# A change to a kernel

A Trainium2 kernel in raw Bass. Each change is traced through the code before it is run; then its result is given, and at the end why.

## The kernel

This version passes the check below. Parts that the changes do not touch are left out, as marked.

~~~python
from contextlib import ExitStack
import concourse.bass as bass
from concourse import mybir
ALU = mybir.AluOpType
ACT = mybir.ActivationFunctionType
AX = mybir.AxisListType
F32 = mybir.dt.float32
BF16 = mybir.dt.bfloat16
I32 = mybir.dt.int32
P = 128
EPS = 1e-5
ROUND = float(2 ** 23)
LOWEST = -1e38
def macaron_kernel(nc, t_in, out):
    x_in = t_in["L0_attn_x"]
    NB, T, D = x_in.shape
    assert D == P and T % P == 0
    J = T // P
    NT = NB * J
    E, _, F2 = t_in["L0_ffn_gate_up_proj"].shape
    FM = F2 // 2
    FC = FM // P
    FS = t_in["L0_ffn_w_gate"].shape[0]
    SC = FS // P
    CF = t_in["L0_attn_cwk"].shape[1]
    CC = CF // P
    NBLK = NT + E - 1
    WMIX = ("k", "v", "r")
    KD = 2
    ctx = ExitStack()
    with ctx:
        def sb(name, shape, dt=F32):
            return ctx.enter_context(nc.sbuf_tensor(name, shape, dt))
        def sem(name):
            return ctx.enter_context(nc.semaphore(name))
        bank = [ctx.enter_context(nc.psum_tensor(f"bank{i}", [P, 512], F32)) for i in range(8)]
        slots_dram = nc.dram_tensor("slots_dram", [NBLK * P, D], F32, kind="Internal").ap()
        moe_dram = nc.dram_tensor("moe_dram", [NBLK * P, D], F32, kind="Internal").ap()
        ROW = F2 + FC * D
# ... lines 40 to 55 left out
        cwv = sb("cwv", [P, CC, D])
        VEC = ["ln1_g", "ln1_b", "ln2_g", "ln2_b", "tm_mix_k", "tm_mix_v", "tm_mix_r",
# ... lines 58 to 64 left out
        before = sb("before", [P, P], BF16)
# ... lines 66 to 72 left out
        X = sb("X", [P, NT, D])
# ... lines 74 to 92 left out
        steps = sb("steps", [P, E, NT])
# ... lines 94 to 103 left out
        NXB = 4
# ... lines 105 to 110 left out
        def tiles(ap, b):
            return ap[:, J * b:J * b + J, :]
        def flat(ap, b):
            return ap[:, J * b:J * b + J, :].rearrange("p t d -> p (t d)")
        def two(name, shape):
            return [sb(f"{name}{i}", shape) for i in range(2)]
        a_stats = two("a_stats", [P, J, 6])
        a_mv = two("a_mv", [P, J, 2])
        a_veps = two("a_veps", [P, 2 * J])
        a_rstd = two("a_rstd", [P, 2 * J])
        h1 = [tiles(xn, i) for i in range(2)]
        a_in = [tiles(xn, 2 + i) for i in range(2)]
        x2 = [xnT[:, i, :].rearrange("p (t d) -> p t d", d=D) for i in range(2)]
        h2 = [xnT[:, 2 + i, :].rearrange("p (t d) -> p t d", d=D) for i in range(2)]
        dh = sg
        kk = [zero_rows[:, 0:T], zero_rows[:, T:2 * T], act[0], act[1]]
        h1T = two("h1T", [P, T + 1])
# ... lines 128 to 130 left out
        d_out = two("d_out", [P, T])
        d_neg = two("d_neg", [P, T])
        d_pos = d_out
        e2b, e1b, e2, e1 = d_now, d_old, d_neg, d_pos
# ... lines 135 to 137 left out
        num_new = two("num_new", [P, T])
# ... lines 139 to 146 left out
        h2T = two("h2T", [P, T + 1])
        mix_k = two("mix_k", [P, T])
        mix_r = two("mix_r", [P, T])
        th_rr = two("th_rr", [P, T])
# ... lines 151 to 192 left out
        s_yb = sem("s_yb")
        s_yst = [sem(f"s_yst{i}") for i in range(NXB)]
        s_yg = [sem(f"s_yg{b}") for b in range(NB)]
        s_x1 = sem("s_x1")
        s_out = sem("s_out")
        ATT = ["a_stats", "a_mv", "a_veps", "a_rstd", "a_norm", "h1Tp", "h1T", "k", "v", "r", "th_r", "peak",
               "d_now", "d_out", "d_old", "d_neg", "d_pos", "e2b", "e1b", "e2", "e1", "kv", "aa", "bb",
               "num_new", "num_old", "den_old", "den", "num", "rden", "wkv", "rw", "wo", "x2", "c_stats",
               "c_mv", "c_veps", "c_rstd", "h2", "h2Tp", "h2T", "dh", "mix_k", "mix_r", "cwk", "pos_kk",
               "kk_d", "kk_g", "rr", "th_rr", "cwv", "x12", "rcv", "x_att"]
        sa = {n: sem("s_" + n + "_a") for n in ATT}
        s_edge = sem("s_edge")
        s_omix = sem("s_omix")
# ... lines 206 to 246 left out
            def load_block(n, i):
                sp.dma_start(xb[n % NXB][:, :], slots_dram[bass.ts(i, P), :]).then_inc(s_xb[n % NXB], 16)
# ... lines 249 to 270 left out
        def _(g):
# ... lines 272 to 300 left out
            def scatter(v):
# ... lines 302 to 304 left out
                for b in range(NB):
                    g.wait_ge(s_xs, v * NB + b + 1)
                    for t in range(J * b, J * b + J):
                        g.indirect_dma_start(
                            out=slots_dram, out_offset=bass.IndirectOffsetOnAxis(ap=slot[:, t:t + 1], axis=0),
                            in_=xs[:, t, :], in_offset=None).then_inc(s_scat, 16)
            def gather(v):
                for k in range(NXB):
# ... lines 313 to 318 left out
            def rwkv():
                def rstd_in(b):
                    i, n = b % 2, b + 1
                    g.wait_ge(sa["a_mv"], n)
                    g.tensor_scalar(a_veps[i][:, 0:J], a_mv[i][:, :, 1], EPS, None, ALU.add)
                    g.tensor_scalar(a_veps[i][:, J:2 * J], a_mv[i][:, :, 1], 1.0 + EPS, EPS * EPS,
                                    ALU.mult, ALU.add).then_inc(sa["a_veps"], 1)
                    g.wait_ge(sa["a_veps"], n)
                    if b >= 2:
                        g.wait_ge(sa["a_norm"], b - 1)
                    g.tensor_tensor(a_rstd[i][:, :], a_veps[i][:, :], half_neg[:, 0:2 * J], ALU.pow
                                    ).then_inc(sa["a_rstd"], 1)
                def rstd_mid(b):
                    i, n = b % 2, b + 1
                    g.wait_ge(sa["c_mv"], n)
                    g.tensor_scalar(c_veps[i][:, :], c_mv[i][:, :, 1], EPS, None, ALU.add
                                    ).then_inc(sa["c_veps"], 1)
                    g.wait_ge(sa["c_veps"], n)
                    if b >= 2:
                        g.wait_ge(sa["h2"], b - 1)
                    g.tensor_tensor(c_rstd[i][:, :], c_veps[i][:, :], half_neg[:, 0:J], ALU.pow
                                    ).then_inc(sa["c_rstd"], 1)
                def differences(b):
                    i, n = b % 2, b + 1
                    g.wait_ge(sa["peak"], n)
                    if b >= 2:
                        g.wait_ge(sa["aa"], b - 1)
                    g.tensor_tensor(d_old[i][:, :], peak[i][:, 0:T], peak[i][:, 1:T + 1], ALU.subtract
                                    ).then_inc(sa["d_old"], 1)
                    g.wait_ge(sa["d_out"], n)
                    if b >= 2:
                        g.wait_ge(sa["num_new"], b - 1)
                    g.tensor_scalar(d_neg[i][:, :], d_out[i][:, :], 0.0, None, ALU.min
                                    ).then_inc(sa["d_neg"], 1)
                    g.wait_ge(sa["d_neg"], n)
                    g.tensor_tensor(d_pos[i][:, :], d_out[i][:, :], d_neg[i][:, :], ALU.subtract
                                    ).then_inc(sa["d_pos"], 1)
                def change(b):
                    i, n = b % 2, b + 1
                    g.wait_ge(sa["h2T"], n)
                    if b >= 2:
                        g.wait_ge(sa["mix_r"], b - 1)
                    g.tensor_tensor(dh[i][:, :], h2T[i][:, 1:T + 1], h2T[i][:, 0:T], ALU.subtract
                                    ).then_inc(sa["dh"], 1)
                def old_parts(b):
                    i, n = b % 2, b + 1
                    g.wait_ge(sa["e1"], n)
                    g.wait_ge(sa["aa"], n)
                    if b >= 2:
                        g.wait_ge(sa["num"], b - 1)
                    g.tensor_tensor(num_old[i][:, :], e1[i][:, :], aa[i][:, 0:T], ALU.mult
                                    ).then_inc(sa["num_old"], 1)
                    g.wait_ge(sa["bb"], n)
                    if b >= 2:
                        g.wait_ge(sa["wkv"], b - 1)
                    g.tensor_tensor(den_old[i][:, :], e1[i][:, :], bb[i][:, 0:T], ALU.mult
                                    ).then_inc(sa["den_old"], 1)
                    g.wait_ge(sa["den_old"], n)
                    g.wait_ge(sa["e2"], n)
                    g.tensor_tensor(den_old[i][:, :], den_old[i][:, :], e2[i][:, :], ALU.add
                                    ).then_inc(sa["den"], 1)
                def squares(b):
                    n = b + 1
                    for c in range(CC - KD, CC):
                        g.wait_ge(sa["pos_kk"], CC * b + c + 1)
                        g.tensor_tensor(kk[c][:, :], kk[c][:, :], kk[c][:, :], ALU.mult
                                        ).then_inc(sa["kk_g"], 1)
                def two_inputs(b):
                    i, n = b % 2, b + 1
                    g.wait_ge(sa["x2"], n)
                    g.tensor_tensor(flat(X, b), flat(X, b), x2[i][:, :, :].rearrange("p t d -> p (t d)"),
                                    ALU.add).then_inc(sa["x12"], 1)
                for b in range(NB + 1):
                    if b < NB:
                        rstd_in(b)
                    if b:
                        rstd_mid(b - 1)
                    if b < NB:
                        differences(b)
                    if b:
                        change(b - 1)
                        two_inputs(b - 1)
                        squares(b - 1)
                    if b < NB:
                        old_parts(b)
            for i in range(2):
                g.memset(h1T[i][:, 0:1], 0.0)
                g.memset(h2T[i][:, 0:1], 0.0)
# ... lines 407 to 418 left out
        def _(a):
# ... lines 420 to 424 left out
            def ffn_front(v):
                for b in range(NB):
                    a.wait_ge(s_xnTp, v * NB + b + 1)
                    a.copy(xnT[:, b, :], bank[b % 2][:, :]).then_inc(s_xnT, 1)
                a.wait_ge(s_best, v + 1)
                a.activation(th_score[:, :], best[:, :], ACT.Tanh, scale=0.5).then_inc(s_thsc, 1)
                for b in range(NB):
                    if b == 0:
                        a.wait_ge(s_score, v + 1)
                    if v:
                        a.wait_ge(s_x1, NB * v)
                    for t in range(J * b, J * b + J):
                        i = a.activation(xs[:, t, :], xn[:, t, :], ACT.Copy, scale=score[:, t:t + 1])
                    i.then_inc(s_xs, 1)
                for b in range(NB):
                    for c in range(SC):
                        n = (v * NB + b) * SC + c
                        a.wait_ge(s_sgu, n + 1)
                        if n >= SC:
                            a.wait_ge(s_sact, n + 1 - SC)
                        a.activation(sg[c][:, :], bank[2 + 2 * c][:, :], ACT.Silu).then_inc(s_ssilu, 1)
            def moe(v):
                def silu(i, k):
                    n = v * NBLK + i
                    a.wait_ge(s_mgu, n + 1)
                    a.activation(mg[k % 2][:, :], bank[2 + k % 2][:, 0:FM], ACT.Silu).then_inc(s_mg, 1)
                def turn(i, k):
                    n = v * NBLK + i
                    a.wait_ge(s_maTp, n + 1)
                    a.copy(maT[k % 2][:, :, :].rearrange("p c f -> p (c f)"),
                           bank[4 + k % 2][:, 0:FM]).then_inc(s_maT, 1)
# ... lines 456 to 460 left out
                LAG = 3
# ... lines 462 to 480 left out
            def rwkv():
                def exp_row(b, name, out_, in_, scale=1.0, bias=0.0):
                    a.activation(out_[b % 2][:, :], in_[b % 2][:, :], ACT.Exp, scale=scale, bias=bias
                                 ).then_inc(sa[name], 1)
                def turned_in(b):
                    i, n = b % 2, b + 1
                    a.wait_ge(sa["h1Tp"], n)
                    if b == 0:
                        a.wait_ge(s_watt, 16 * (len(VEC) + 7))
                        a.wait_ge(s_edge, 1)
                    if b >= 2:
                        a.wait_ge(sa["r"], b - 1)
                    a.activation(h1T[i][:, 1:T + 1], bank[0][:, :], ACT.Identity,
                                 scale=vec["ln1_g"][:, 0:1], bias=vec["ln1_b"][:, 0:1]
                                 ).then_inc(sa["h1T"], 1)
                def turned_mid(b):
                    i, n = b % 2, b + 1
                    a.wait_ge(sa["h2Tp"], n)
                    if b >= 2:
                        a.wait_ge(sa["mix_r"], b - 1)
                    a.activation(h2T[i][:, 1:T + 1], bank[5][:, :], ACT.Identity,
                                 scale=vec["ln2_g"][:, 0:1], bias=vec["ln2_b"][:, 0:1]
                                 ).then_inc(sa["h2T"], 1)
                def state_exps(b):
                    n = b + 1
                    a.wait_ge(sa["d_now"], n)
                    if b >= 2:
                        a.wait_ge(sa["bb"], b - 1)
                    exp_row(b, "e2b", e2b, d_now)
                    a.wait_ge(sa["d_old"], n)
                    if b == 0:
                        a.wait_ge(s_prep, 1)
                    exp_row(b, "e1b", e1b, d_old, bias=decay[:, 0:1])
                def out_exps(b):
                    n = b + 1
                    a.wait_ge(sa["d_pos"], n)
                    if b >= 2:
                        a.wait_ge(sa["den"], b - 1)
                        a.wait_ge(sa["num_new"], b - 1)
                    exp_row(b, "e2", e2, d_neg)
                    exp_row(b, "e1", e1, d_pos, scale=-1.0)
                    a.wait_ge(sa["r"], n)
                    if b >= 2:
                        a.wait_ge(sa["rw"], b - 1)
                    a.activation(th_r[b % 2][:, :], bank[3][:, :], ACT.Tanh, scale=0.5
                                 ).then_inc(sa["th_r"], 1)
                def relus(b):
                    for c in range(CC):
                        a.wait_ge(sa["cwk"], CC * b + c + 1)
                        if b >= 1:
                            a.wait_ge(sa["cwv"], b)
                        a.activation(kk[c][:, :], bank[6 + c % 2][:, :], ACT.Relu
                                     ).then_inc(sa["pos_kk"], 1)
                def gate(b):
                    a.wait_ge(sa["rr"], b + 1)
                    if b >= 2:
                        a.wait_ge(sa["rcv"], b - 1)
                    a.activation(th_rr[b % 2][:, :], bank[4][:, :], ACT.Tanh, scale=0.5
                                 ).then_inc(sa["th_rr"], 1)
                for b in range(NB + 1):
                    if b < NB:
                        turned_in(b)
                    if b:
                        turned_mid(b - 1)
                    if b < NB:
                        state_exps(b)
                        out_exps(b)
                    if b:
                        relus(b - 1)
                        gate(b - 1)
            ffn_front(0)
            moe(0)
            a.wait_ge(s_watt, 16 * (len(VEC) + 7))
# ... lines 554 to 558 left out
        def _(d):
            def norm_ffn(v, b):
# ... lines 561 to 563 left out
                else:
                    d.wait_ge(sa["x_att"], b + 1)
                for t in range(J * b, J * b + J):
                    i = d.bn_stats(stats[:, t, :], X[:, t, :])
# ... lines 568 to 648 left out
            def moe(v):
                def xT(i, k):
                    n = v * NBLK + i
                    d.wait_ge(s_xbTp, n + 1)
                    d.tensor_copy(xbT[k % 2][:, :], bank[k % 2][:, 0:P]
                                  ).then_inc(s_xbT, 1)
                def gate(i, k):
                    n = v * NBLK + i
                    d.wait_ge(s_mg, n + 1)
                    d.tensor_tensor(ma[k % 2][:, :], mg[k % 2][:, :], bank[2 + k % 2][:, FM:2 * FM],
                                    ALU.mult).then_inc(s_ma, 1)
                def y(i, k):
                    n = v * NBLK + i
                    d.wait_ge(s_my, n + 1)
                    if n >= NXB:
                        d.wait_ge(s_yst[k % NXB], 16 * (n // NXB))
                    d.tensor_scalar(yb[k % NXB][:, :], bank[6 + k % 2][:, 0:P], 0.5,
                                    None, ALU.mult).then_inc(s_yb, 1)
                o = v * NBLK
                def slot(i):
                    if i + 2 < NBLK:
                        xT(i + 2, o + i + 2)
                    if 0 <= i < NBLK:
                        gate(i, o + i)
                    if i >= 2:
                        y(i - 2, o + i - 2)
                first = NXB + 2
                loops = (NBLK - 2 - first) // NXB
                for i in range(-2, first):
                    slot(i)
                with d.Fori(0, loops) as r:
                    for k in range(NXB):
                        i = r * NXB + (first + k)
                        n = o + first + k
                        xT(i + 2, n + 2)
                        gate(i, n)
                        d.wait_ge(s_my, i + (o - 1))
                        d.wait_ge(s_yst[(n - 2) % NXB], r * 16 + 16 * ((n - 2) // NXB))
                        d.tensor_scalar(yb[(n - 2) % NXB][:, :], bank[6 + n % 2][:, 0:P], 0.5,
                                        None, ALU.mult).then_inc(s_yb, 1)
                for i in range(first + loops * NXB, NBLK + 2):
                    slot(i)
            def ffn(v):
                for b in range(NB):
                    norm_ffn(v, b)
                    if b:
                        scale_ffn(v, b - 1)
                scale_ffn(v, NB - 1)
                route(v)
                shared(v)
                moe(v)
            def add_moe(v):
                for b in range(NB):
                    d.wait_ge(s_yg[b], 16 * J * (v + 1))
                    d.tensor_tensor(flat(X, b), flat(X, b), flat(yg, b), ALU.add).then_inc(s_x1, 1)
            def prepare():
                d.wait_ge(s_watt, 16 * (len(VEC) + 7))
                for j, m in enumerate(WMIX):
                    i = d.tensor_scalar(one_minus[:, j:j + 1], vec["tm_mix_" + m][:, :], -1.0, 1.0,
                                        ALU.mult, ALU.add)
                i.then_inc(s_omix, 1)
                d.wait_ge(s_omix, 1)
                for j, m in enumerate(WMIX):
                    d.tensor_scalar(w_now[m][:, :], w_tm[m][:, :], vec["tm_mix_" + m][:, 0:1], None, ALU.mult)
                    i = d.tensor_scalar(w_prev[m][:, :], w_tm[m][:, :], one_minus[:, j:j + 1], None, ALU.mult)
                i.then_inc(s_wmix, 1)
            def prepare_decay():
                d.wait_ge(s_dexp, 1)
                d.tensor_scalar(decay[:, :], decay_exp[:, :], -1.0, None, ALU.mult).then_inc(s_prep, 1)
                d.wait_ge(s_prep, 1)
                d.tensor_copy(decay_row[:, :], decay[:, 0:1].to_broadcast([P, T])).then_inc(s_prep, 1)
                d.wait_ge(s_prep, 2)
            def rwkv():
                def wait(name, n):
                    if n > 0:
                        d.wait_ge(sa[name], n)
                def inputs(b):
                    i, n = b % 2, b + 1
                    d.wait_ge(s_yg[b], 16 * J)
                    d.tensor_tensor(flat(X, b), flat(X, b), flat(yg, b), ALU.add).then_inc(s_x1, 1)
                    d.wait_ge(s_x1, n)
                    for j in range(J):
                        m = d.bn_stats(a_stats[i][:, j, :], X[:, J * b + j, :])
                    m.then_inc(sa["a_stats"], 1)
                    d.wait_ge(sa["a_stats"], n)
                    wait("a_veps", b - 1)
                    for j in range(J):
                        m = d.bn_aggr(a_mv[i][:, j, :], a_stats[i][:, j, :])
                    m.then_inc(sa["a_mv"], 1)
                def mid(b):
                    i, n = b % 2, b + 1
                    d.wait_ge(sa["wo"], n)
                    wait("x12", b - 1)
                    d.scalar_tensor_tensor(out=x2[i][:, :, :].rearrange("p t d -> p (t d)"),
                                           in0=bank[4][:, :], scalar=0.5,
                                           in1=a_in[i][:, :, :].rearrange("p t d -> p (t d)"),
                                           op0=ALU.mult, op1=ALU.add).then_inc(sa["x2"], 1)
                    d.wait_ge(sa["x2"], n)
                    for j in range(J):
                        m = d.bn_stats(c_stats[i][:, j, :], x2[i][:, j, :])
                    m.then_inc(sa["c_stats"], 1)
                    d.wait_ge(sa["c_stats"], n)
                    wait("c_veps", b - 1)
                    for j in range(J):
                        m = d.bn_aggr(c_mv[i][:, j, :], c_stats[i][:, j, :])
                    m.then_inc(sa["c_mv"], 1)
                def norm_in(b):
                    i, n = b % 2, b + 1
                    d.wait_ge(sa["a_rstd"], n)
                    wait("h1Tp", b - 1)
                    for j in range(J):
                        d.tensor_scalar(h1[i][:, j, :], X[:, J * b + j, :], a_mv[i][:, j, 0:1],
                                        a_rstd[i][:, J + j:J + j + 1], ALU.subtract, ALU.mult)
                        m = d.tensor_scalar(a_in[i][:, j, :], X[:, J * b + j, :], a_mv[i][:, j, 0:1],
                                            a_rstd[i][:, j:j + 1], ALU.subtract, ALU.mult)
                    m.then_inc(sa["a_norm"], 1)
                def norm_mid(b):
                    i, n = b % 2, b + 1
                    d.wait_ge(sa["c_rstd"], n)
                    wait("h2Tp", b - 1)
                    for j in range(J):
                        m = d.tensor_scalar(h2[i][:, j, :], x2[i][:, j, :], c_mv[i][:, j, 0:1],
                                            c_rstd[i][:, j:j + 1], ALU.subtract, ALU.mult)
                    m.then_inc(sa["h2"], 1)
                def peaks(b):
                    i, n = b % 2, b + 1
                    d.wait_ge(sa["k"], n)
                    if b == 0:
                        prepare_decay()
                        d.wait_ge(s_edge, 1)
                    wait("d_old", b - 1)
                    d.tensor_tensor_scan(peak[i][:, 1:T + 1], decay_row[:, :], bank[1][:, :], LOWEST,
                                         ALU.add, ALU.max).then_inc(sa["peak"], 1)
                    d.wait_ge(sa["peak"], n)
                    d.tensor_tensor(d_now[i][:, :], bank[1][:, :], peak[i][:, 1:T + 1], ALU.subtract
                                    ).then_inc(sa["d_now"], 1)
                    wait("den_old", b - 1)
                    d.scalar_tensor_tensor(out=d_out[i][:, :], in0=bank[1][:, :],
                                           scalar=vec["time_first"][:, 0:1], in1=peak[i][:, 0:T],
                                           op0=ALU.add, op1=ALU.subtract).then_inc(sa["d_out"], 1)
                def mixes(b):
                    i, n = b % 2, b + 1
                    d.wait_ge(sa["dh"], n)
                    wait("cwk", CC * (b - 1))
                    d.scalar_tensor_tensor(out=mix_k[i][:, :], in0=dh[i][:, :],
                                           scalar=vec["cm_mix_k"][:, 0:1], in1=h2T[i][:, 0:T],
                                           op0=ALU.mult, op1=ALU.add).then_inc(sa["mix_k"], 1)
                    wait("rr", b - 1)
                    d.scalar_tensor_tensor(out=mix_r[i][:, :], in0=dh[i][:, :],
                                           scalar=vec["cm_mix_r"][:, 0:1], in1=h2T[i][:, 0:T],
                                           op0=ALU.mult, op1=ALU.add).then_inc(sa["mix_r"], 1)
                def states(b):
                    i, n = b % 2, b + 1
                    d.wait_ge(sa["e2b"], n)
                    d.wait_ge(sa["v"], n)
                    d.tensor_tensor(kv[i][:, :], e2b[i][:, :], bank[2][:, :], ALU.mult
                                    ).then_inc(sa["kv"], 1)
                    d.wait_ge(sa["e1b"], n)
                    wait("den", b - 1)
                    d.tensor_tensor_scan(bb[i][:, 1:T + 1], e1b[i][:, :], e2b[i][:, :], 0.0,
                                         ALU.mult, ALU.add).then_inc(sa["bb"], 1)
                    d.wait_ge(sa["kv"], n)
                    wait("num_old", b - 1)
                    d.tensor_tensor_scan(aa[i][:, 1:T + 1], e1b[i][:, :], kv[i][:, :], 0.0,
                                         ALU.mult, ALU.add).then_inc(sa["aa"], 1)
                    d.wait_ge(sa["e2"], n)
                    wait("wo", b - 1)
                    d.tensor_tensor(num_new[i][:, :], e2[i][:, :], bank[2][:, :], ALU.mult
                                    ).then_inc(sa["num_new"], 1)
                def squares(b):
                    for c in range(KD):
                        d.wait_ge(sa["pos_kk"], CC * b + c + 1)
                        d.tensor_tensor(kk[c][:, :], kk[c][:, :], kk[c][:, :], ALU.mult
                                        ).then_inc(sa["kk_d"], 1)
                def divide(b):
                    i, n = b % 2, b + 1
                    d.wait_ge(sa["num_old"], n)
                    d.wait_ge(sa["num_new"], n)
                    d.tensor_tensor(num_new[i][:, :], num_new[i][:, :], num_old[i][:, :], ALU.add
                                    ).then_inc(sa["num"], 1)
                    d.wait_ge(sa["den"], n)
                    d.reciprocal(den_old[i][:, :], den_old[i][:, :]).then_inc(sa["rden"], 1)
                    d.wait_ge(sa["rden"], n)
                    d.tensor_tensor(num_new[i][:, :], num_new[i][:, :], den_old[i][:, :], ALU.mult
                                    ).then_inc(sa["wkv"], 1)
                    d.wait_ge(sa["wkv"], n)
                    d.wait_ge(sa["th_r"], n)
                    d.scalar_tensor_tensor(out=rw[i][:, :], in0=th_r[i][:, :], scalar=1.0,
                                           in1=num_new[i][:, :], op0=ALU.add, op1=ALU.mult
                                           ).then_inc(sa["rw"], 1)
                def outputs(b):
                    i, n = b % 2, b + 1
                    d.wait_ge(sa["th_rr"], n)
                    d.wait_ge(sa["cwv"], n)
                    d.scalar_tensor_tensor(out=th_rr[i][:, :], in0=th_rr[i][:, :], scalar=1.0,
                                           in1=bank[5][:, :], op0=ALU.add, op1=ALU.mult
                                           ).then_inc(sa["rcv"], 1)
                    d.wait_ge(sa["rcv"], n)
                    d.wait_ge(sa["x12"], n)
                    d.scalar_tensor_tensor(out=flat(X, b), in0=th_rr[i][:, :], scalar=0.5,
                                           in1=flat(X, b), op0=ALU.mult, op1=ALU.add
                                           ).then_inc(sa["x_att"], 1)
                for b in range(NB + 1):
                    if b < NB:
                        inputs(b)
                    if b:
                        mid(b - 1)
                    if b < NB:
                        norm_in(b)
                    if b:
                        norm_mid(b - 1)
                    if b < NB:
                        peaks(b)
                    if b:
                        mixes(b - 1)
                    if b < NB:
                        states(b)
                    if b:
                        squares(b - 1)
                    if b < NB:
                        divide(b)
                    if b:
                        outputs(b - 1)
            ffn(0)
            prepare()
            rwkv()
# ... lines 875 to 877 left out
        def _(t):
# ... lines 879 to 885 left out
            def front(v):
                def turn(b):
                    t.wait_ge(s_xn, v * NB + b + 1)
                    if v * NB + b >= 2:
                        t.wait_ge(s_xnT, v * NB + b - 1)
                    for j in range(J):
                        m = t.transpose(bank[b % 2][:, j * P:j * P + P], xn[:, J * b + j, :], ident[:, :])
                    m.then_inc(s_xnTp, 1)
# ... lines 894 to 941 left out
            def moe(v):
                o = v * NBLK
                def turn_x(n, landed):
                    t.wait_ge(s_xb[n % NXB], landed)
                    t.transpose(bank[n % 2][:, 0:P], xb[n % NXB][:, :], ident[:, :]).then_inc(s_xbTp, 1)
                def gate_up_block(n, i, row):
                    t.wait_ge(s_xbT, i + (o + 1))
                    t.matmul(bank[2 + n % 2][:, :], xbT[n % 2][:, :], experts[:, bass.ds(row, F2)],
                             start=True, stop=True).then_inc(s_mgu, 1)
                def turn_a(n, i):
                    t.wait_ge(s_ma, i + (o + 1))
                    for c in range(FC):
                        m = t.transpose(bank[4 + n % 2][:, c * P:c * P + P], ma[n % 2][:, c * P:c * P + P],
                                        ident[:, :])
                    m.then_inc(s_maTp, 1)
                def down_block(n, i, row):
                    t.wait_ge(s_maT, i + (o + 1))
                    for c in range(FC):
                        m = t.matmul(bank[6 + n % 2][:, 0:P], maT[n % 2][:, c, :],
                                     experts[:, bass.ds(row + (F2 + c * D), D)],
                                     start=(c == 0), stop=(c == FC - 1))
                    m.then_inc(s_my, 1)
                def rows(i, n):
                    _, values = nc.values_load_multi_w_load_instructions(
                        block_row[0:1, bass.ds(i, n)], engines=[mybir.EngineType.PE],
                        min_val=0, max_val=(E - 1) * ROW,
                        skip_runtime_bounds_check_because="VectorE counted at most E - 1 experts")
                    return values
                def slot(i):
                    if i + 2 < NBLK:
                        turn_x(o + i + 2, 16 * ((o + i + 2) // NXB + 1))
                    if 0 <= i + 1 < NBLK:
                        gate_up_block(o + i + 1, i + 1, rows(i + 1, 1)[0])
                    if 0 <= i < NBLK:
                        turn_a(o + i, i)
                    if i == NBLK:
                        t.wait_ge(s_yb, o + i - 2)
                    if 0 <= i - 1:
                        down_block(o + i - 1, i - 1, rows(i - 1, 1)[0])
                t.wait_ge(s_bexp, 3 * v + 3)
                t.wait_ge(s_sres, (v + 1) * NB)
                if v == 0:
                    t.wait_ge(s_wmoe, 16 * (E // 4 + E))
                first = 1
                loops = (NBLK - 2 - first) // NXB
                for i in range(-2, first):
                    slot(i)
                with t.Fori(0, loops) as r:
                    row = rows(r * NXB + (first - 1), NXB + 2)
                    for k in range(NXB):
                        i = r * NXB + (first + k)
                        n = o + first + k
                        turn_x(n + 2, r * 16 + 16 * ((n + 2) // NXB + 1))
                        gate_up_block(n + 1, i + 1, row[k + 2])
                        turn_a(n, i)
                        down_block(n - 1, i - 1, row[k])
                for i in range(first + loops * NXB, NBLK + 1):
                    slot(i)
            def ffn(v):
                front(v)
                shared(v)
                moe(v)
            def rwkv():
                def wait(name, n):
                    if n > 0:
                        t.wait_ge(sa[name], n)
                def turn(b, bank_, src, name):
                    for j in range(J):
                        m = t.transpose(bank_[:, j * P:j * P + P], src[b % 2][:, j, :], ident[:, :])
                    m.then_inc(sa[name], 1)
                def turn_in(b):
                    t.wait_ge(sa["a_norm"], b + 1)
                    wait("h1T", b)
                    turn(b, bank[0], h1, "h1Tp")
                def turn_mid(b):
                    t.wait_ge(sa["h2"], b + 1)
                    wait("rcv", b)
                    turn(b, bank[5], h2, "h2Tp")
                def kvr(b):
                    i = b % 2
                    t.wait_ge(sa["h1T"], b + 1)
                    if b == 0:
                        t.wait_ge(s_wmix, 1)
                        t.wait_ge(s_yb, NBLK)
                    for m, bk, free in (("k", 1, "d_out"), ("v", 2, "num_new"), ("r", 3, "th_r")):
                        wait(free, b)
                        t.matmul(bank[bk][:, :], w_now[m][:, :], h1T[i][:, 1:T + 1], start=True, stop=False)
                        t.matmul(bank[bk][:, :], w_prev[m][:, :], h1T[i][:, 0:T], start=False, stop=True
                                 ).then_inc(sa[m], 1)
                def channel(b):
                    i = b % 2
                    t.wait_ge(sa["mix_k"], b + 1)
                    for c in range(CC):
                        wait("pos_kk", CC * b + c - 1)
                        t.matmul(bank[6 + c % 2][:, :], cwk[:, c * P:c * P + P], mix_k[i][:, :],
                                 start=True, stop=True).then_inc(sa["cwk"], 1)
                    t.wait_ge(sa["mix_r"], b + 1)
                    t.wait_ge(sa["x2"], b + 1)
                    for j in range(J):
                        m = t.matmul(bank[4][:, j * P:j * P + P], mix_r[i][:, j * P:j * P + P], cwr[:, :],
                                     start=True, stop=True)
                    m.then_inc(sa["rr"], 1)
                    t.wait_ge(sa["kk_d"], KD * (b + 1))
                    t.wait_ge(sa["kk_g"], (CC - KD) * (b + 1))
                    t.wait_ge(sa["h2T"], b + 1)
                    for j in range(J):
                        for c in range(CC):
                            m = t.matmul(bank[5][:, j * P:j * P + P], kk[c][:, j * P:j * P + P],
                                         cwv[:, c, :], start=(c == 0), stop=(c == CC - 1))
                    m.then_inc(sa["cwv"], 1)
                def project(b):
                    t.wait_ge(sa["rw"], b + 1)
                    wait("th_rr", b)
                    for j in range(J):
                        m = t.matmul(bank[4][:, j * P:j * P + P], rw[b % 2][:, j * P:j * P + P], wo[:, :],
                                     start=True, stop=True)
                    m.then_inc(sa["wo"], 1)
                for b in range(NB + 1):
                    if b < NB:
                        turn_in(b)
                    if b:
                        turn_mid(b - 1)
                    if b < NB:
                        kvr(b)
                    if b:
                        channel(b - 1)
                    if b < NB:
                        project(b)
            ffn(0)
            rwkv()
            ffn(1)
_INS = ["L0_attn_x", "L0_attn_ln1_g", "L0_attn_ln1_b", "L0_attn_ln2_g", "L0_attn_ln2_b",
# ... lines 1074 to 1078 left out
def kernel(**inputs):
# ... lines 1080 to 1085 left out
    for name in _INS:
        a = _np.ascontiguousarray(inputs[name])
        arrays[f"in_{name}_dram"] = a
        args[name] = nc.dram_tensor(f"in_{name}_dram", a.shape, _mybir.dt.from_np(a.dtype),
                                    kind="ExternalInput").ap()
    shape = inputs["L0_attn_x"].shape
    out = nc.dram_tensor("out_0_dram", shape, _mybir.dt.float32, kind="ExternalOutput").ap()
# ... lines 1093 to 1096 left out
~~~

## The check

Each version is built for the chip and then run in the instruction-level simulator with its race detector on. The run must end, and the outputs must be finite and agree with the reference within bounds. A version can fail by a data race, a semaphore race, a deadlock, NaN or inf, wrong values, a read of memory that it has not written, or a refusal by the build. The simulator fills memory that was never written with NaN and refuses most reads of bytes that still belong to an earlier tile.

## Change 1, to the kernel above

~~~diff
--- before.py
+++ after.py
@@ -26,7 +26,6 @@
     CC = CF // P
     NBLK = NT + E - 1
     WMIX = ("k", "v", "r")
-    KD = 2
     ctx = ExitStack()
     with ctx:
         def sb(name, shape, dt=F32):
@@ -195,11 +194,16 @@
         s_yg = [sem(f"s_yg{b}") for b in range(NB)]
         s_x1 = sem("s_x1")
         s_out = sem("s_out")
+        def pipelined(steps):
+            for j in range(NB + max(lag for _, lag in steps)):
+                for step, lag in steps:
+                    if 0 <= j - lag < NB:
+                        step(j - lag)
         ATT = ["a_stats", "a_mv", "a_veps", "a_rstd", "a_norm", "h1Tp", "h1T", "k", "v", "r", "th_r", "peak",
                "d_now", "d_out", "d_old", "d_neg", "d_pos", "e2b", "e1b", "e2", "e1", "kv", "aa", "bb",
                "num_new", "num_old", "den_old", "den", "num", "rden", "wkv", "rw", "wo", "x2", "c_stats",
                "c_mv", "c_veps", "c_rstd", "h2", "h2Tp", "h2T", "dh", "mix_k", "mix_r", "cwk", "pos_kk",
-               "kk_d", "kk_g", "rr", "th_rr", "cwv", "x12", "rcv", "x_att"]
+               "kk", "a_in", "rr", "th_rr", "cwv", "x12", "rcv", "x_att"]
         sa = {n: sem("s_" + n + "_a") for n in ATT}
         s_edge = sem("s_edge")
         s_omix = sem("s_omix")
@@ -338,21 +342,22 @@
                         g.wait_ge(sa["h2"], b - 1)
                     g.tensor_tensor(c_rstd[i][:, :], c_veps[i][:, :], half_neg[:, 0:J], ALU.pow
                                     ).then_inc(sa["c_rstd"], 1)
-                def differences(b):
+                def fall(b):
                     i, n = b % 2, b + 1
                     g.wait_ge(sa["peak"], n)
                     if b >= 2:
                         g.wait_ge(sa["aa"], b - 1)
                     g.tensor_tensor(d_old[i][:, :], peak[i][:, 0:T], peak[i][:, 1:T + 1], ALU.subtract
                                     ).then_inc(sa["d_old"], 1)
-                    g.wait_ge(sa["d_out"], n)
-                    if b >= 2:
-                        g.wait_ge(sa["num_new"], b - 1)
-                    g.tensor_scalar(d_neg[i][:, :], d_out[i][:, :], 0.0, None, ALU.min
-                                    ).then_inc(sa["d_neg"], 1)
-                    g.wait_ge(sa["d_neg"], n)
-                    g.tensor_tensor(d_pos[i][:, :], d_out[i][:, :], d_neg[i][:, :], ALU.subtract
-                                    ).then_inc(sa["d_pos"], 1)
+                def block_input(b):
+                    i, n = b % 2, b + 1
+                    g.wait_ge(sa["a_rstd"], n)
+                    if b >= 2:
+                        g.wait_ge(sa["x2"], b - 1)
+                    for j in range(J):
+                        m = g.tensor_scalar(a_in[i][:, j, :], X[:, J * b + j, :], a_mv[i][:, j, 0:1],
+                                            a_rstd[i][:, j:j + 1], ALU.subtract, ALU.mult)
+                    m.then_inc(sa["a_in"], 1)
                 def change(b):
                     i, n = b % 2, b + 1
                     g.wait_ge(sa["h2T"], n)
@@ -377,30 +382,14 @@
                     g.wait_ge(sa["e2"], n)
                     g.tensor_tensor(den_old[i][:, :], den_old[i][:, :], e2[i][:, :], ALU.add
                                     ).then_inc(sa["den"], 1)
-                def squares(b):
-                    n = b + 1
-                    for c in range(CC - KD, CC):
-                        g.wait_ge(sa["pos_kk"], CC * b + c + 1)
-                        g.tensor_tensor(kk[c][:, :], kk[c][:, :], kk[c][:, :], ALU.mult
-                                        ).then_inc(sa["kk_g"], 1)
                 def two_inputs(b):
                     i, n = b % 2, b + 1
                     g.wait_ge(sa["x2"], n)
+                    g.wait_ge(sa["a_in"], n)
                     g.tensor_tensor(flat(X, b), flat(X, b), x2[i][:, :, :].rearrange("p t d -> p (t d)"),
                                     ALU.add).then_inc(sa["x12"], 1)
-                for b in range(NB + 1):
-                    if b < NB:
-                        rstd_in(b)
-                    if b:
-                        rstd_mid(b - 1)
-                    if b < NB:
-                        differences(b)
-                    if b:
-                        change(b - 1)
-                        two_inputs(b - 1)
-                        squares(b - 1)
-                    if b < NB:
-                        old_parts(b)
+                pipelined([(fall, 1), (rstd_mid, 2), (rstd_in, 0), (old_parts, 1), (two_inputs, 2),
+                           (change, 2), (block_input, 0)])
             for i in range(2):
                 g.memset(h1T[i][:, 0:1], 0.0)
                 g.memset(h2T[i][:, 0:1], 0.0)
@@ -498,7 +487,7 @@
                     a.wait_ge(sa["h2Tp"], n)
                     if b >= 2:
                         a.wait_ge(sa["mix_r"], b - 1)
-                    a.activation(h2T[i][:, 1:T + 1], bank[5][:, :], ACT.Identity,
+                    a.activation(h2T[i][:, 1:T + 1], bank[0][:, :], ACT.Identity,
                                  scale=vec["ln2_g"][:, 0:1], bias=vec["ln2_b"][:, 0:1]
                                  ).then_inc(sa["h2T"], 1)
                 def state_exps(b):
@@ -512,42 +501,44 @@
                         a.wait_ge(s_prep, 1)
                     exp_row(b, "e1b", e1b, d_old, bias=decay[:, 0:1])
                 def out_exps(b):
-                    n = b + 1
-                    a.wait_ge(sa["d_pos"], n)
+                    i, n = b % 2, b + 1
+                    a.wait_ge(sa["d_out"], n)
                     if b >= 2:
                         a.wait_ge(sa["den"], b - 1)
                         a.wait_ge(sa["num_new"], b - 1)
-                    exp_row(b, "e2", e2, d_neg)
+                    a.activation(d_neg[i][:, :], d_out[i][:, :], ACT.Relu, scale=-1.0).then_inc(sa["d_neg"], 1)
+                    a.wait_ge(sa["d_neg"], n)
+                    a.activation(d_pos[i][:, :], d_out[i][:, :], ACT.Relu).then_inc(sa["d_pos"], 1)
+                    exp_row(b, "e2", e2, d_neg, scale=-1.0)
+                    a.wait_ge(sa["d_pos"], n)
                     exp_row(b, "e1", e1, d_pos, scale=-1.0)
-                    a.wait_ge(sa["r"], n)
+                def receptance(b):
+                    a.wait_ge(sa["r"], b + 1)
                     if b >= 2:
                         a.wait_ge(sa["rw"], b - 1)
                     a.activation(th_r[b % 2][:, :], bank[3][:, :], ACT.Tanh, scale=0.5
                                  ).then_inc(sa["th_r"], 1)
-                def relus(b):
+                def squared_relus(b):
+                    def square(c):
+                        a.wait_ge(sa["pos_kk"], CC * b + c + 1)
+                        a.activation(kk[c][:, :], kk[c][:, :], ACT.Square).then_inc(sa["kk"], 1)
                     for c in range(CC):
                         a.wait_ge(sa["cwk"], CC * b + c + 1)
                         if b >= 1:
                             a.wait_ge(sa["cwv"], b)
                         a.activation(kk[c][:, :], bank[6 + c % 2][:, :], ACT.Relu
                                      ).then_inc(sa["pos_kk"], 1)
+                        if c:
+                            square(c - 1)
+                    square(CC - 1)
                 def gate(b):
                     a.wait_ge(sa["rr"], b + 1)
                     if b >= 2:
                         a.wait_ge(sa["rcv"], b - 1)
                     a.activation(th_rr[b % 2][:, :], bank[4][:, :], ACT.Tanh, scale=0.5
                                  ).then_inc(sa["th_rr"], 1)
-                for b in range(NB + 1):
-                    if b < NB:
-                        turned_in(b)
-                    if b:
-                        turned_mid(b - 1)
-                    if b < NB:
-                        state_exps(b)
-                        out_exps(b)
-                    if b:
-                        relus(b - 1)
-                        gate(b - 1)
+                pipelined([(state_exps, 1), (out_exps, 1), (receptance, 1), (turned_mid, 2),
+                           (turned_in, 0), (squared_relus, 2), (gate, 2)])
             ffn_front(0)
             moe(0)
             a.wait_ge(s_watt, 16 * (len(VEC) + 7))
@@ -731,13 +722,14 @@
                         m = d.bn_stats(a_stats[i][:, j, :], X[:, J * b + j, :])
                     m.then_inc(sa["a_stats"], 1)
                     d.wait_ge(sa["a_stats"], n)
-                    wait("a_veps", b - 1)
+                    wait("a_in", b - 1)
                     for j in range(J):
                         m = d.bn_aggr(a_mv[i][:, j, :], a_stats[i][:, j, :])
                     m.then_inc(sa["a_mv"], 1)
                 def mid(b):
                     i, n = b % 2, b + 1
                     d.wait_ge(sa["wo"], n)
+                    d.wait_ge(sa["a_in"], n)
                     wait("x12", b - 1)
                     d.scalar_tensor_tensor(out=x2[i][:, :, :].rearrange("p t d -> p (t d)"),
                                            in0=bank[4][:, :], scalar=0.5,
@@ -757,10 +749,8 @@
                     d.wait_ge(sa["a_rstd"], n)
                     wait("h1Tp", b - 1)
                     for j in range(J):
-                        d.tensor_scalar(h1[i][:, j, :], X[:, J * b + j, :], a_mv[i][:, j, 0:1],
-                                        a_rstd[i][:, J + j:J + j + 1], ALU.subtract, ALU.mult)
-                        m = d.tensor_scalar(a_in[i][:, j, :], X[:, J * b + j, :], a_mv[i][:, j, 0:1],
-                                            a_rstd[i][:, j:j + 1], ALU.subtract, ALU.mult)
+                        m = d.tensor_scalar(h1[i][:, j, :], X[:, J * b + j, :], a_mv[i][:, j, 0:1],
+                                            a_rstd[i][:, J + j:J + j + 1], ALU.subtract, ALU.mult)
                     m.then_inc(sa["a_norm"], 1)
                 def norm_mid(b):
                     i, n = b % 2, b + 1
@@ -815,11 +805,6 @@
                     wait("wo", b - 1)
                     d.tensor_tensor(num_new[i][:, :], e2[i][:, :], bank[2][:, :], ALU.mult
                                     ).then_inc(sa["num_new"], 1)
-                def squares(b):
-                    for c in range(KD):
-                        d.wait_ge(sa["pos_kk"], CC * b + c + 1)
-                        d.tensor_tensor(kk[c][:, :], kk[c][:, :], kk[c][:, :], ALU.mult
-                                        ).then_inc(sa["kk_d"], 1)
                 def divide(b):
                     i, n = b % 2, b + 1
                     d.wait_ge(sa["num_old"], n)
@@ -848,27 +833,8 @@
                     d.scalar_tensor_tensor(out=flat(X, b), in0=th_rr[i][:, :], scalar=0.5,
                                            in1=flat(X, b), op0=ALU.mult, op1=ALU.add
                                            ).then_inc(sa["x_att"], 1)
-                for b in range(NB + 1):
-                    if b < NB:
-                        inputs(b)
-                    if b:
-                        mid(b - 1)
-                    if b < NB:
-                        norm_in(b)
-                    if b:
-                        norm_mid(b - 1)
-                    if b < NB:
-                        peaks(b)
-                    if b:
-                        mixes(b - 1)
-                    if b < NB:
-                        states(b)
-                    if b:
-                        squares(b - 1)
-                    if b < NB:
-                        divide(b)
-                    if b:
-                        outputs(b - 1)
+                pipelined([(peaks, 1), (mid, 2), (inputs, 0), (states, 1), (norm_mid, 2), (outputs, 3),
+                           (norm_in, 0), (mixes, 2), (divide, 1)])
             ffn(0)
             prepare()
             rwkv()
@@ -968,16 +934,16 @@
                         skip_runtime_bounds_check_because="VectorE counted at most E - 1 experts")
                     return values
                 def slot(i):
-                    if i + 2 < NBLK:
-                        turn_x(o + i + 2, 16 * ((o + i + 2) // NXB + 1))
-                    if 0 <= i + 1 < NBLK:
-                        gate_up_block(o + i + 1, i + 1, rows(i + 1, 1)[0])
                     if 0 <= i < NBLK:
                         turn_a(o + i, i)
                     if i == NBLK:
                         t.wait_ge(s_yb, o + i - 2)
                     if 0 <= i - 1:
                         down_block(o + i - 1, i - 1, rows(i - 1, 1)[0])
+                    if i + 2 < NBLK:
+                        turn_x(o + i + 2, 16 * ((o + i + 2) // NXB + 1))
+                    if 0 <= i + 1 < NBLK:
+                        gate_up_block(o + i + 1, i + 1, rows(i + 1, 1)[0])
                 t.wait_ge(s_bexp, 3 * v + 3)
                 t.wait_ge(s_sres, (v + 1) * NB)
                 if v == 0:
@@ -991,10 +957,10 @@
                     for k in range(NXB):
                         i = r * NXB + (first + k)
                         n = o + first + k
+                        turn_a(n, i)
+                        down_block(n - 1, i - 1, row[k])
                         turn_x(n + 2, r * 16 + 16 * ((n + 2) // NXB + 1))
                         gate_up_block(n + 1, i + 1, row[k + 2])
-                        turn_a(n, i)
-                        down_block(n - 1, i - 1, row[k])
                 for i in range(first + loops * NXB, NBLK + 1):
                     slot(i)
             def ffn(v):
@@ -1011,18 +977,19 @@
                     m.then_inc(sa[name], 1)
                 def turn_in(b):
                     t.wait_ge(sa["a_norm"], b + 1)
-                    wait("h1T", b)
+                    if b == 0:
+                        t.wait_ge(s_yb, NBLK)
+                    wait("h2T", b - 1)
                     turn(b, bank[0], h1, "h1Tp")
                 def turn_mid(b):
                     t.wait_ge(sa["h2"], b + 1)
-                    wait("rcv", b)
-                    turn(b, bank[5], h2, "h2Tp")
+                    wait("h1T", min(b + 2, NB))
+                    turn(b, bank[0], h2, "h2Tp")
                 def kvr(b):
                     i = b % 2
                     t.wait_ge(sa["h1T"], b + 1)
                     if b == 0:
                         t.wait_ge(s_wmix, 1)
-                        t.wait_ge(s_yb, NBLK)
                     for m, bk, free in (("k", 1, "d_out"), ("v", 2, "num_new"), ("r", 3, "th_r")):
                         wait(free, b)
                         t.matmul(bank[bk][:, :], w_now[m][:, :], h1T[i][:, 1:T + 1], start=True, stop=False)
@@ -1041,9 +1008,9 @@
                         m = t.matmul(bank[4][:, j * P:j * P + P], mix_r[i][:, j * P:j * P + P], cwr[:, :],
                                      start=True, stop=True)
                     m.then_inc(sa["rr"], 1)
-                    t.wait_ge(sa["kk_d"], KD * (b + 1))
-                    t.wait_ge(sa["kk_g"], (CC - KD) * (b + 1))
-                    t.wait_ge(sa["h2T"], b + 1)
+                def channel_out(b):
+                    t.wait_ge(sa["kk"], CC * (b + 1))
+                    wait("rcv", b)
                     for j in range(J):
                         for c in range(CC):
                             m = t.matmul(bank[5][:, j * P:j * P + P], kk[c][:, j * P:j * P + P],
@@ -1056,17 +1023,8 @@
                         m = t.matmul(bank[4][:, j * P:j * P + P], rw[b % 2][:, j * P:j * P + P], wo[:, :],
                                      start=True, stop=True)
                     m.then_inc(sa["wo"], 1)
-                for b in range(NB + 1):
-                    if b < NB:
-                        turn_in(b)
-                    if b:
-                        turn_mid(b - 1)
-                    if b < NB:
-                        kvr(b)
-                    if b:
-                        channel(b - 1)
-                    if b < NB:
-                        project(b)
+                pipelined([(project, 2), (channel_out, 3), (turn_mid, 2), (turn_in, 0), (kvr, 0),
+                           (channel, 2)])
             ffn(0)
             rwkv()
             ffn(1)
~~~

### Trace

1. The diff in order.
- `KD` goes; `pipelined(steps)` is added; semaphores `kk_d`, `kk_g` become `kk`, `a_in`.
- GpSimd: `differences` becomes `fall`; new `block_input` writes `a_in`; `squares` goes; `two_inputs` gains a wait.
- ScalarE: `turned_mid` reads bank 0; `out_exps` makes `d_neg`/`d_pos`; `receptance` is split off; `squared_relus` squares `kk`.
- VectorE: `a_in` waits in `inputs` and `mid`; `norm_in` writes only `h1`; `squares` goes.
- TensorE `moe`: in `slot` and in the `Fori` body, `turn_a` and `down_block` now precede `turn_x` and `gate_up_block`.
- TensorE `rwkv`: `turn_mid` uses bank 0; waits change; `channel_out` is split off; lag order.

2. `d_neg`, `d_pos`. Are the values the same? Relu with `scale=-1.0` gives -min(d,0), and Exp with `scale=-1.0` then gives exp(min(d,0)), as before. `d_pos` = max(d,0), equal to d - min(d,0). At t=0, d is about 1e38: Relu(-1e38)=0, exp(-1e38)=0, both finite. The in-place order holds through `a.wait_ge(sa["d_neg"], n)` and `a.wait_ge(sa["d_pos"], n)`. Reuse of `d_neg` two blocks later is covered by the waits on `den` and `num_new` at b-1. Relu, Exp and Square are ACTIVATE functions on SBUF operands.

3. `a_in` now comes from GpSimd. The operands are SBUF only, so the Trainium skill's rule that GpSimd cannot touch PSUM is respected. Does it read finished data? `a_rstd` n is waited, and `a_mv` n was waited in `rstd_in`; X was written before `a_mv` on VectorE. Who overwrites what it reads? `a_mv[i]` for b waits `a_in` >= b-1, so block b-2 has been read; `rstd_in(b)` waits on that `a_mv`, so `a_rstd` and `a_veps` follow. `two_inputs` changes X only after `a_in` n and `x2` n. `mid` waits `a_in` n, and `block_input(b)` waits `x2` b-1 before reusing the slot. Closed by those waits.

4. Bank 0 shared by `turn_in` and `turn_mid`. TensorE order at trip j: `turn_mid(j-2)`, `turn_in(j)`, `kvr(j)`.
- j=1: `turn_in(1)` follows `kvr(0)`, which waited `h1T` 1, so the bank was read.
- j=2: `turn_mid(0)` waits `h1T` 2; `turn_in(2)` waits `h2T` 1.
- With NB=4, j=5: `turn_mid(3)` waits `h1T` 4; the read of `turn_mid(2)`'s data needs `h2T` 3. `channel(2)` at j=4 waited `mix_k` 3, which follows `dh` 3 and so `h2T` 3.
No collision remains on bank 0.

5. `kk` and bank 5. `channel_out(b)` waits `kk` >= CC*(b+1), which only `square` increments, each after `pos_kk`. The next Relu over `kk[c]` waits `cwv` b. Bank 5 is rewritten after `rcv` b. The old waits on `kk_d` and `kk_g` go with their increments; no printed line still names either.

6. Could the `rwkv` lags lock? At trip j, `project(j-2)` needs `divide(j-2)` from VectorE trip j-1; `channel_out(j-3)` needs squares from ScalarE trip j-1; `turn_mid(j-2)` needs `norm_mid(j-2)`, whose `mid` needs that `project`; `outputs(j-3)` needs the `channel_out` issued earlier in the TensorE trip; `kvr(j)` needs `peaks(j-1)`, `states(j-1)` and `receptance(j-1)`, all before anything that needs `kvr(j)`. `mixes(j-2)` needs `change(j-2)`, after `old_parts(j-1)`, which needs `states(j-1)`, earlier on VectorE. No cycle among these.

7. `moe` on TensorE, by hand at v=0, o=0. New `slot`:
- slot(-2): `turn_x(0)`. `s_xbTp`=1. `gate_up_block` is skipped, since i+1=-1.
- slot(-1): `turn_x(1)`, `s_xbTp`=2; `gate_up_block(0)` waits `s_xbT` 1.
- slot(0): first `turn_a(0, 0)`, whose first line is `t.wait_ge(s_ma, i + (o + 1))`, so `s_ma` >= 1. `turn_x(2)` comes after it.

8. Who raises `s_ma` to 1? VectorE `gate(0)`. No hunk touches VectorE's `moe`. Its `slot` is:
- slot(-2): `xT(0)`, wait `s_xbTp` 1, `s_xbT`=1.
- slot(-1): `xT(1)`, wait `s_xbTp` 2, `s_xbT`=2.
- slot(0): `if i + 2 < NBLK: xT(i + 2, o + i + 2)` comes first, then `gate(i, o + i)`.
`xT(2)` has `d.wait_ge(s_xbTp, n + 1)` with n=2, so `s_xbTp` >= 3.

9. Is there another route to the third `s_xbTp`? The printed increment is in `turn_x`: one per block. Two have been issued; the third sits behind `turn_a(0)` in TensorE program order. The waits are in each engine's own instruction stream, and the overview page of the Trainium skill says each engine has its own stream and program counter and synchronizes only through semaphores. TensorE's reorder window pulls only LDWEIGHTS ahead, and MATMULs stay in order; a transpose is a MATMUL there. So it cannot overtake the wait.

10. Does ScalarE break the ring? `silu(0)` needs `s_mgu` 1, which `gate_up_block(0)` gives; `s_mg` becomes 1. But `gate(0)` is still behind `xT(2)` on VectorE, so `s_ma` stays 0. ScalarE's left-out ordering does not matter, because it increments neither `s_ma` nor `s_xbTp` in the printed lines. Could the guard `i + 2 < NBLK` skip `xT(2)`? NBLK = NT + E - 1; `xn` must hold four groups of J tiles, so NT >= 4 and 2 < NBLK holds.

11. Did the old order avoid this? It issued `turn_x(2)` and `gate_up_block(1)` before `turn_a(0)`: `s_xbTp` reached 3, `xT(2)` went, `gate(0)` followed. The new order reverses exactly that pair, so each engine waits on what the other has next: TensorE on `s_ma` 1, VectorE on `s_xbTp` 3. The `Fori` body has the same shape (`turn_a(n, i)` before `turn_x(n + 2, …)`, against `xT(i + 2, …)` before `gate(i, n)`), but it is never reached.

12. Weighing: the `rwkv` changes, though larger, closed in steps 2 to 6, with hidden buffer aliases unseen. The ring in `moe(0)` is met earlier than any `rwkv` code and depends on no timing. The forecast is a deadlock in the first expert stage, with TensorE at `turn_a(0)` and VectorE at `xT(2)`.

Verdict before the run: it deadlocks (chance of passing: 3 in 100).

### Result

The version deadlocked.

~~~text
DeadlockException: Deadlock detected!
simulate(): machine quiescent with 29 timeline(s) still parked — deadlock:
  core 0 I-1304: parked on SemWait { wait: SyncWait { sync_type: semaphore, id: 140, ant_name: Some("s_xbTp"), wait_mode: sem_ge_imm, wait_value: Some(3), wait_reg: None }, receive_overhead_ns: 7 }
  core 0 I-2152: parked on SemWait { wait: SyncWait { sync_type: semaphore, id: 144, ant_name: Some("s_ma"), wait_mode: sem_ge_imm, wait_value: Some(1), wait_reg: None }, receive_overhead_ns: 29 }
[cut]
~~~

## Trying a fix

Steps 7 to 9 found this ring: `s_xbTp` at 3 is VectorE's wait in `xT(2)`, `s_ma` at 1 TensorE's in `turn_a(0)`; the message is cut. VectorE must issue `gate` before `xT`, in `slot` and `Fori` alike; that keeps TensorE's new order.

~~~diff
--- before.py
+++ after.py
@@ -658,8 +658,8 @@
                 o = v * NBLK
                 def slot(i):
+                    if 0 <= i < NBLK:
+                        gate(i, o + i)
                     if i + 2 < NBLK:
                         xT(i + 2, o + i + 2)
-                    if 0 <= i < NBLK:
-                        gate(i, o + i)
                     if i >= 2:
                         y(i - 2, o + i - 2)
@@ -672,6 +672,6 @@
                         i = r * NXB + (first + k)
                         n = o + first + k
+                        gate(i, n)
                         xT(i + 2, n + 2)
-                        gate(i, n)
                         d.wait_ge(s_my, i + (o - 1))
                         d.wait_ge(s_yst[(n - 2) % NXB], r * 16 + 16 * ((n - 2) // NXB))
~~~

`gate(i)` needs `silu(i)`, whose `gate_up_block(i)` is issued one slot earlier, so `turn_a(i)` and then `turn_x(i + 2)` can go. The `xbT`, `ma` and bank reuses stay ordered. The new risk is ScalarE's left-out order: `down_block(i - 1)` now precedes `gate_up_block(i + 1)`, so ScalarE must issue turn i - 1 before silu i + 1, which is likely. A fault in `rwkv` could also have been hidden. Passing is the likelier outcome. Chance of passing: 80 in 100.

The patched version passed the check.

The run confirms that VectorE's new order cures the ring in the simulator (the patched version was not run on a chip). TensorE's new order stays; VectorE gives up issuing `xT` ahead of `gate`. Moving `turn_x` back before `turn_a` on TensorE would be another place to mend. The forecast guessed at ScalarE's left-out order, and the pass bears it out. The `Fori` hunk was not tested alone; by the code the same ring would stand in VectorE's loop whenever it runs a trip, and its trip count rests on left-out sizes.

## Why change 1 failed

The rule: a wait holds back every later instruction of its engine, so two engines must not each put a wait ahead of the increment that the other needs first. It comes from the code's waits and the overview page of the Trainium skill. A chip would hang too, since the cycle depends on no timing (not run). Before the change, `turn_x` stood ahead of `turn_a`.

The trace in hindsight. The forecast was right, and steps 7 to 9 decided it. Step 10 took its bound from left-out sizes, but the result confirms that `xT(2)` exists.

The result settles that ScalarE's unseen ordering opens no way round. The deadlock alone left the `rwkv` schedule of step 6 open; the patched version, which changes only VectorE's order in `moe`, passed the check, so those parts hold in the simulator.

To carry over. When one engine's instructions in a software-pipelined loop are reordered, replay the first slots of every engine that exchanges semaphores with it, and look for a wait now placed before the increment that its partner needs first.
